# A change to a kernel

A Trainium2 kernel in raw Bass. Each change is traced through the code before it is run; then its result is given, and at the end why.

## The inputs

The reference program's inputs, by name, type and shape:

~~~text
L0_attn_a_x: float32 [2, 2048, 256]
L0_attn_a_wq: float32 [256, 48]
L0_attn_a_wk: float32 [256, 48]
L0_attn_a_wv: float32 [256, 256]
L0_attn_a_wo: float32 [256, 256]
L0_attn_a_head_dirs: float32 [16, 3]
L0_attn_a_scale: float32 [1]
L0_attn_b_w_qkv: float32 [768, 256]
L0_attn_b_b_qkv: float32 [768]
L0_attn_b_w_out: float32 [256, 256]
L0_attn_b_b_out: float32 [256]
L0_ffn_router_w: float32 [256, 8]
L0_ffn_router_b: float32 [8]
L0_ffn_expert_w: float32 [8, 256, 256]
L0_ffn_expert_b: float32 [8, 256]
~~~

## The kernel

This version passes the check below. Parts that the changes do not touch are left out, as marked.

~~~python
from contextlib import ExitStack
import numpy as np
import concourse.bass as bass
from concourse import mybir
F32 = mybir.dt.float32
BF16 = mybir.dt.bfloat16
ALU = mybir.AluOpType
ACT = mybir.ActivationFunctionType
AX = mybir.AxisListType.X
ds = bass.ds
P = 128
B, T, C, H = 2, 2048, 256, 16
HD = C // H
KC = C // P
NT = T // P
CH = 4
NCH = NT // CH
NTT = B * NT
CW = CH * P
NE = 8
BH = B * H
CHUNK_STEPS = 3
# ... lines 23 to 25 left out
A_TERMS = [(0, 0), (0, 1), (0, 2), (1, 0), (1, 1), (2, 0)]
A_D = 4
A_ROWS = A_D * len(A_TERMS)
A_K = A_ROWS + 3
# ... lines 30 to 38 left out
class Linked:
    def __init__(self, eng, sem, base=0):
        self.eng, self.sem, self.base, self.n = eng, sem, base, 0
    def __call__(self, ins):
        self.n += 1
        ins.then_inc(self.sem, 1)
        self.eng.wait_ge(self.sem, self.base + self.n)
def hybrid_kernel(nc, io):
    with ExitStack() as whole:
        def sb(name, shape, dt=F32, ctx=whole):
            return ctx.enter_context(nc.sbuf_tensor(name, shape, dt))
        def ps(name, shape, dt=F32, ctx=whole):
            return ctx.enter_context(nc.psum_tensor(name, shape, dt))
        VO = sb("VO", [P, BH, NT, HD])
# ... lines 53 to 59 left out
        VO_tiles = VO[:].rearrange("p (b h) t d -> p b h t d", b=B)
        parts_a = {s: nc.dram_tensor(f"parts_a_{s}", [BH, len(A_TERMS), A_D, T], BF16).ap() for s in "qk"}
        parts_b = {s: nc.dram_tensor(f"parts_b_{s}", [BH, 3, HD, T], BF16).ap() for s in "qk"}
        x_kept = nc.dram_tensor("x_kept", [B, T, C], F32).ap()
# ... lines 64 to 66 left out
        def chunk_stats(link, n, scratch):
            moments, meanvar, word = scratch
            nc.vector.memset(word[:], 0.0)
            for t in range(CH):
                last = nc.vector.bn_stats(moments[:, t, :], X[:, ds(n * CH + t, 1), :].rearrange("p a n -> p (a n)"))
            link(last)
            nc.vector.memset(word[:], 0.0)
            for t in range(CH):
                last = nc.vector.bn_aggr(meanvar[:, t, :], moments[:, t, :])
            link(last)
            nc.vector.tensor_scalar(MEAN[:, ds(n * CH, CH)], meanvar[:, :, 0], 1.0, None, ALU.mult)
            link(nc.vector.tensor_scalar(RS[:, ds(n * CH, CH)], meanvar[:, :, 1], LN_EPS, None, ALU.add))
        def normalise_tile(out, tile):
            return nc.vector.tensor_scalar(out, X[:, ds(tile, 1), :].rearrange("p a n -> p (a n)"),
                                           MEAN[:, ds(tile, 1)], RS[:, ds(tile, 1)], ALU.subtract, ALU.mult)
        def rstd_stage(name):
            with ExitStack() as ctx:
                rooted = ctx.enter_context(nc.semaphore(name + "_rooted"))
# ... lines 85 to 87 left out
                        nc.scalar.activation(RS[:], RS[:], ACT.Sqrt).then_inc(rooted, 1)
                    @block.vector
                    def _(dve):
                        dve.wait_ge(rooted, 1)
                        nc.vector.reciprocal(RS[:], RS[:])
        def load_stage():
            with ExitStack() as ctx:
                st = stats_scratch("ld", ctx)
# ... lines 96 to 114 stand in the diff
                    return ctx.enter_context(nc.semaphore("pa_" + name))
                wqk = sb("pa_wqk", [P, KC, 112], ctx=ctx)
                wv = sb("pa_wv", [P, KC, C], ctx=ctx)
# ... lines 118 to 124 stand in the diff
                part = [sb(f"pa_part{i}", [P, CW], BF16, ctx=ctx) for i in range(3)]
                psT = ps("pa_psT", [P, KC, CW], ctx=ctx)
                psV = ps("pa_psV", [P, CH, C], ctx=ctx)
                psQ = ps("pa_psQ", [P, CW], ctx=ctx)
                psZ = ps("pa_psZ", [P, CW], ctx=ctx)
                weights_in, normed, transposed, xnT_ready = sem("weights_in"), sem("normed"), sem("transposed"), sem("xnT_ready")
                v_ready, v_taken, q_ready, q_taken = sem("v_ready"), sem("v_taken"), sem("q_ready"), sem("q_taken")
                z_ready, z_taken, split, stored = sem("z_ready"), sem("z_taken"), sem("split"), sem("stored")
                with nc.Block() as block:
                    @block.sync
                    def _(sp):
                        sp.dma_start(wqk[:], io["wqk"].rearrange("(k p) n -> p k n", p=P)).then_inc(weights_in, 16)
                        sp.dma_start(wv[:], io["wv"].rearrange("(k p) n -> p k n", p=P)).then_inc(weights_in, 16)
                        sp.dma_start(spread[:], io["spread"]).then_inc(weights_in, 16)
                        sp.dma_start(qscale[:], io["qscale"]).then_inc(weights_in, 16)
                        n_store = 2 * len(A_TERMS)
                        with sp.Fori(0, B) as b:
                            with sp.Fori(0, NCH) as c:
                                sp.wait_ge(split, (b * NCH + c) * 3 + 3)
                                for s, half in (("q", 0), ("k", 1)):
                                    for j, terms in enumerate(A_TERMS):
                                        src = part[terms[half]][64 * half:64 * half + 64, :]
                                        dst = parts_a[s][ds(b * H, H), j, :, ds(c * CW, CW)]
                                        sp.dma_start(dst, src).then_inc(stored, 16)
# ... lines 149 to 165 stand in the diff
                                dve.wait_ge(z_taken, n * 3 + 3)
# ... lines 167 to 208 stand in the diff
            m0 = max(0, -(-(first_tile - strip) // CH))
            if m0 >= CH:
                return None
            moving = weights.rearrange("p (m j n) -> p m j n", j=CH, n=P)[:, m0:, strip, :]
            return nc.tensor.matmul(acc[32 * strip:32 * strip + 32, m0 * P:BANK], values, moving,
                                    start=stop[0], stop=stop[1], skip_group_check=True)
        def attention_a_stage():
            units1 = [(i, c, min(c + BANK, (i + 1) * P)) for i in range(NT) for c in range(0, (i + 1) * P, BANK)]
# ... lines 217 to 219 left out
            with ExitStack() as ctx:
                def sem(name):
                    return ctx.enter_context(nc.semaphore("aa_" + name))
                q1 = [sb(f"aa_q1_{i}", [P, T], BF16, ctx=ctx) for i in range(2)]
                k1 = [sb(f"aa_k1_{i}", [P, T], BF16, ctx=ctx) for i in range(2)]
                q2 = [sb(f"aa_q2_{i}", [P, T], BF16, ctx=ctx) for i in range(2)]
                k2 = [sb(f"aa_k2_{i}", [P, T], BF16, ctx=ctx) for i in range(2)]
# ... lines 227 to 237 left out
                mrow = sb("aa_mrow", [3 * NT, P], BF16, ctx=ctx)
                u = sb("aa_u", [P, BANK], ctx=ctx)
                rsum = sb("aa_rsum", [P, CH, CH], ctx=ctx)
                ps1 = [ps(f"aa_ps1_{i}", [P, BANK], ctx=ctx) for i in range(2)]
                ps2 = [ps(f"aa_ps2_{i}", [P, 2 * BANK], ctx=ctx) for i in range(2)]
                acc = ps("aa_acc", [P, BANK], ctx=ctx)
                psT = ps("aa_psT", [P, CH, P], ctx=ctx)
                psM = psT[:, 0, :].bitcast(BF16)[:, 0:P]
                u_view = psT[:].rearrange("p m (j e) -> p m j e", j=CH)
                masks_in, cleared, consts = sem("masks_in"), sem("cleared"), sem("consts")
                in1, in2 = [sem("in1_0"), sem("in1_1")], [sem("in2_0"), sem("in2_1")]
                ready1, taken1 = sem("ready1"), sem("taken1")
                ready2, exped = sem("ready2"), sem("exped")
                pv_done = sem("pv_done")
                split = sem("split")
                m_turned, m_row, m_in = sem("m_turned"), sem("m_row"), sem("m_in")
                v_copied, acc_copied = sem("v_copied"), sem("acc_copied")
                u_turned, normalised = sem("u_turned"), sem("normalised")
                summed, max_steps, clear_steps = sem("summed"), sem("max_steps"), sem("clear_steps")
                max_links, split_links = CH, 5
                def all_steps(eng, step):
                    step(0, 0, 0)
                    step(1, 1, 0)
                    with eng.Fori(1, BH // 2 - 1) as k:
# ... lines 262 to 269 left out
                with nc.Block() as block:
                    @block.sync
                    def _(sp):
                        sp.dma_start(masks[:], io["masks"].rearrange("m p n -> p m n")).then_inc(masks_in, 16)
                        sp.wait_ge(cleared, 1)
                        def load(head, q, k, done):
                            for side, dst in (("q", q), ("k", k)):
                                src = parts_a[side][ds(head, 1)].rearrange("a e r t -> (a e r) t")
                                sp.dma_start(dst[0:A_ROWS, :], src).then_inc(done, 16)
                        def load_max(head, par):
                            sp.wait_ge(m_row, head + 1)
                            sp.dma_start(q2[par][A_ROWS:A_K, :].rearrange("a (t n) -> a t n", n=P), mrow[:]).then_inc(m_in, 16)
                        for g in range(2):
                            load(g, q1[g], k1[g], in1[g])
                            load(g, q2[g], k2[g], in2[g])
                        load_max(0, 0)
                        for g in range(2):
                            sp.wait_ge(ready1, n1 * (g + 1))
                            load(g + 2, q1[g], k1[g], in1[g])
                        def step(s, par, half):
                            if has_head(s, 1):
                                load_max(s + 1, 1 - par)
                            if has_head(s, 4):
                                sp.wait_ge(ready1, n1 * (s + 3))
                                load(s + 4, q1[par], k1[par], in1[par])
                            if has_head(s, 2):
                                sp.wait_ge(ready2, n2 * (s + 1))
                                load(s + 2, q2[par], k2[par], in2[par])
                        with sp.Fori(0, BH // 2 - 2) as k:
                            step(k * 2, 0, k)
                            step(k * 2 + 1, 1, k)
                        for s in range(BH - 4, BH):
                            step(s, s % 2, s // 2)
# ... lines 303 to 312 stand in the diff
                            nc.vector.memset(v[:, :, HD], 1.0)
                        nc.vector.memset(mparts[:].bitcast(mybir.dt.uint32), 0)
                        nc.vector.memset(zeros[:], 0.0)
                        nc.vector.memset(rsum[:], 0.0).then_inc(cleared, 1)
                        dve.wait_ge(masks_in, 16)
                        nc.vector.tensor_copy(maskb[:], masks[:])
                        nc.vector.tensor_copy(identb[:], identf[:]).then_inc(consts, 1)
                        def normalise(head):
                            dve.wait_ge(u_turned, head + 1)
                            nc.vector.reciprocal(rsum[:], u_view[:, :, :, HD]).then_inc(summed, 1)
                            dve.wait_ge(summed, head + 1)
                            nc.vector.tensor_tensor(head_out(head), u_view[:, :, :, 0:HD],
                                                    rsum[:].unsqueeze(3).broadcast_to([P, CH, CH, HD]),
                                                    ALU.mult).then_inc(normalised, 1)
                        def maxima(head, before=None):
                            for n, (i, c0, c1) in enumerate(units1):
# ... lines 329 to 331 left out
                                if n == NORMALISE_AT and before is not None:
                                    normalise(before)
                            dve.wait_ge(taken1, head * n1 + n1)
                            steps = Linked(dve, max_steps, head * max_links)
                            for c in range(1, CH):
                                steps(nc.vector.tensor_tensor(pmax[:, 0, CH * c:], pmax[:, 0, CH * c:], pmax[:, c, CH * c:], ALU.max))
                            dve.wait_ge(split, head * split_links)
                            steps(nc.vector.tensor_scalar(negmax[:], pmax[:, 0, :], -1.0, None, ALU.mult))
                        maxima(0)
                        maxima(1)
                        def step(s, par, half):
                            before = None if at_first(s) else s - 1
                            if has_head(s, 2):
                                maxima(s + 2, before)
                            else:
                                normalise(before)
                        all_steps(dve, step)
                        normalise(BH - 1)
                    @block.gpsimd
                    def _(pool):
                        pool.wait_ge(cleared, 1)
                        def copy_values(head, par):
                            src = VO[:, ds(head, 1), :, :].rearrange("p a t d -> p (a t) d")
                            nc.gpsimd.tensor_copy(vst[par][:, :, 0:HD], src).then_inc(v_copied, 1)
                        def split_max(head):
                            pool.wait_ge(max_steps, head * max_links + max_links)
                            pool.wait_ge(m_turned, head)
                            high, mid, low = (mparts[:, i * NT:(i + 1) * NT] for i in range(3))
                            steps = Linked(pool, split, head * split_links)
                            steps(nc.gpsimd.tensor_tensor(high, negmax[:], zeros[:], ALU.add))
                            steps(nc.gpsimd.tensor_tensor(mrest[:], negmax[:], high, ALU.subtract))
                            steps(nc.gpsimd.tensor_tensor(mid, mrest[:], zeros[:], ALU.add))
                            steps(nc.gpsimd.tensor_tensor(mrest[:], mrest[:], mid, ALU.subtract))
                            steps(nc.gpsimd.tensor_tensor(low, mrest[:], zeros[:], ALU.add))
# ... lines 366 to 378 left out
                    def _(act):
                        def copy_acc(head):
                            act.wait_ge(pv_done, head * NT + NT)
                            act.wait_ge(u_turned, head)
                            nc.scalar.activation(u[:], acc[:], ACT.Copy).then_inc(acc_copied, 1)
                        def copy_max_row(head):
                            act.wait_ge(m_turned, head + 1)
                            act.wait_ge(m_in, head * 16)
                            nc.scalar.activation(mrow[:], psM[0:3 * NT, :], ACT.Copy).then_inc(m_row, 1)
                        copy_max_row(0)
                        def step(s, par, half):
                            for n, (i, c0, c1) in enumerate(units2):
# ... lines 391 to 403 left out
                    def _(pe):
                        pe.wait_ge(consts, 1)
                        last_unit = {i: n for n, (i, _, _) in enumerate(units2)}
# ... lines 407 to 412 left out
                        def scores1(head, par, n):
# ... lines 414 to 418 left out
                            masked(out, q1[par][:, i * P:(i + 1) * P], k1[par][:, c0:c1], mask).then_inc(ready1, 1)
                        def scores2(head, par, n):
# ... lines 421 to 424 left out
                            for b0 in range(base, c1, BANK):
# ... lines 426 to 430 left out
                                last = masked(out, k2[par][:, i * P:(i + 1) * P], q2[par][:, a0:b0 + BANK], mask)
# ... lines 432 to 443 left out
                        def turn_out(head):
                            pe.wait_ge(acc_copied, head + 1)
                            for m in range(CH):
                                last = nc.tensor.transpose(psT[:, m, :], u[:, m * P:(m + 1) * P], identf[:])
                            last.then_inc(u_turned, 1)
                        def turn_max(head):
                            pe.wait_ge(split, head * split_links + split_links)
# ... lines 451 to 456 left out
                        def step(s, par, half):
# ... lines 458 to 460 left out
                            for m, (i, c0, c1) in enumerate(units2):
# ... lines 462 to 489 left out
        def out_project_stage(name, w_name, b_name, load_x=False):
            with ExitStack() as ctx:
                def sem(n):
                    return ctx.enter_context(nc.semaphore(f"{name}_{n}"))
                w = sb(f"{name}_w", [P, KC, C], ctx=ctx)
                bias = sb(f"{name}_bias", [P, C], ctx=ctx)
                gathered = [sb(f"{name}_gathered{i}", [P, CH, C], ctx=ctx) for i in range(2)]
                oT = [sb(f"{name}_oT{i}", [P, KC, CW], ctx=ctx) for i in range(2)]
                st = stats_scratch(name, ctx)
                psT = [ps(f"{name}_psT{i}", [P, KC, CW], ctx=ctx) for i in range(2)]
# ... lines 500 to 503 left out
                def two_before(b, c):
                    return b * NCH + max(c - 1, 0)
                with nc.Block() as block:
                    @block.sync
                    def _(sp):
                        sp.dma_start(w[:], io[w_name].rearrange("(k p) n -> p k n", p=P)).then_inc(w_in, 16)
                        if b_name:
                            sp.dma_start(bias[:], io[b_name]).then_inc(w_in, 16)
                        if load_x:
                            for b in range(B):
                                sp.dma_start(X[:, b * NT:(b + 1) * NT, :], x_kept[b].rearrange("(t p) c -> p t c", p=P)).then_inc(x_back, 16)
                    @block.scalar
                    def _(act):
                        def gather(b, c):
                            act.wait_ge(turned, two_before(b, c))
                            for t in range(CH):
                                src = VO_tiles[:, ds(b, 1), :, c * CH + t, :].rearrange("p a h d -> p (a h) d")
                                last = nc.scalar.activation(gathered[c % 2][:, t, :].rearrange("p (h d) -> p h d", h=H), src, ACT.Copy)
                            last.then_inc(by_token, 1)
                        with act.Fori(0, B) as b:
                            for c in range(NCH):
                                gather(b, c)
                    @block.tensor
                    def _(pe):
                        def front(b, c):
                            n, par = b * NCH + c, c % 2
                            pe.wait_ge(oT_ready, two_before(b, c))
                            pe.wait_ge(by_token, n + 1)
                            for t in range(CH):
                                for k in range(KC):
                                    last = nc.tensor.transpose(psT[par][:, k, t * P:(t + 1) * P], gathered[par][:, t, k * P:(k + 1) * P], identf[:])
                            last.then_inc(turned, 1)
                        def back(b, c):
                            n, par = b * NCH + c, c % 2
                            pe.wait_ge(added, two_before(b, c))
                            pe.wait_ge(oT_ready, n + 1)
                            for t in range(CH):
                                for k in range(KC):
                                    last = nc.tensor.matmul(psY[par][:, t, :], oT[par][:, k, t * P:(t + 1) * P], w[:, k, :],
                                                            start=(k == 0), stop=(k == KC - 1))
                            last.then_inc(y_ready, 1)
                        pe.wait_ge(w_in, n_in)
                        with pe.Fori(0, B) as b:
                            front(b, 0)
                            for c in range(1, NCH):
                                front(b, c)
                                back(b, c - 1)
                            back(b, NCH - 1)
                    @block.vector
                    def _(dve):
                        def front(b, c):
                            n, par = b * NCH + c, c % 2
                            dve.wait_ge(y_ready, two_before(b, c))
                            dve.wait_ge(turned, n + 1)
                            nc.vector.tensor_copy(oT[par][:], psT[par][:]).then_inc(oT_ready, 1)
                        def back(b, c):
                            n = b * NCH + c
                            link = Linked(dve, stat_steps, n * (CHUNK_STEPS + (1 if b_name else 0)))
                            x_chunk = X[:, ds(n * CH, CH), :]
                            if b_name:
                                link(nc.vector.tensor_tensor(x_chunk, x_chunk, bias[:].unsqueeze(1).broadcast_to([P, CH, C]), ALU.add))
# ... lines 565 to 567 left out
                            chunk_stats(link, n, st)
                        dve.wait_ge(w_in, n_in)
                        with dve.Fori(0, B) as b:
                            front(b, 0)
                            if load_x:
                                dve.wait_ge(x_back, B * 16)
                            for c in range(1, NCH):
                                front(b, c)
                                back(b, c - 1)
                            back(b, NCH - 1)
        def ffn_stage(name):
            HALF = NE // 2
            with ExitStack() as ctx:
                def sem(n):
                    return ctx.enter_context(nc.semaphore(f"{name}_{n}"))
                ew = sb(f"{name}_ew", [P, KC, NE, C], ctx=ctx)
                eb = sb(f"{name}_eb", [NE, C], ctx=ctx)
                rw = sb(f"{name}_rw", [P, KC, NE], ctx=ctx)
                rb = sb(f"{name}_rb", [P, NE], ctx=ctx)
                countdown = sb(f"{name}_countdown", [P, NE], ctx=ctx)
                xn = sb(f"{name}_xn", [P, CH, C], ctx=ctx)
                xnT = [sb(f"{name}_xnT{i}", [P, KC, CW], ctx=ctx) for i in range(2)]
# ... lines 590 to 596 left out
                st = stats_scratch(name, ctx)
                psT = ps(f"{name}_psT", [P, KC, CW], ctx=ctx)
                psL = psT[:, 0, 0:CH * NE].rearrange("p (t e) -> p t e", e=NE)
                psG = psT[0:NE, 1, :].rearrange("p (t n) -> p t n", t=CH)
                psB = ps(f"{name}_psB", [P, CH, C], ctx=ctx)
                psE = [ps(f"{name}_psE{i}", [P, HALF, C], ctx=ctx) for i in range(2)]
                w_in, normed, turned, xnT_ready = sem("w_in"), sem("normed"), sem("turned"), sem("xnT_ready")
# ... lines 604 to 607 left out
                n_chunks, units = B * NCH, 2 * CH
                router_links, x_links = 10, 1 + CH * NE + CHUNK_STEPS
# ... lines 610 to 615 left out
                with nc.Block() as block:
                    @block.sync
                    def _(sp):
                        for k in range(KC):
                            sp.dma_start(ew[:, k, :, :], io["expert_w"][:, k * P:(k + 1) * P, :].rearrange("e p d -> p e d")).then_inc(w_in, 16)
                        sp.dma_start(eb[:], io["expert_b"]).then_inc(w_in, 16)
                        sp.dma_start(rw[:], io["router_w"].rearrange("(k p) n -> p k n", p=P)).then_inc(w_in, 16)
                        sp.dma_start(rb[:], io["router_b"]).then_inc(w_in, 16)
                        sp.dma_start(countdown[:], io["countdown"]).then_inc(w_in, 16)
                    @block.scalar
                    def _(act):
                        def copy_turned(n, par):
                            act.wait_ge(turned, n + 1)
                            nc.scalar.activation(xnT[par][:], psT[:], ACT.Copy).then_inc(xnT_ready, 1)
                        def chunk(n, par, more):
# ... lines 631 to 633 left out
                            nc.scalar.activation(gateT[:], psG, ACT.Copy).then_inc(gateT_ready, 1)
                            if more:
                                copy_turned(n + 1, 1 - par)
                        copy_turned(0, 0)
                        with act.Fori(0, n_chunks // 2 - 1) as k:
# ... lines 639 to 643 left out
                    def _(pe):
                        pe.wait_ge(w_in, 96)
                        def turn(n):
                            for t in range(CH):
                                pe.wait_ge(normed, n * CH + (t + 1))
                                for k in range(KC):
                                    last = nc.tensor.transpose(psT[:, k, t * P:(t + 1) * P], xn[:, t, k * P:(k + 1) * P], identf[:])
                            last.then_inc(turned, 1)
                        def expert_unit(n, par, u):
# ... lines 653 to 655 left out
                            for pair in range(0, HALF, 2):
                                for k in range(KC):
                                    e = half * HALF + pair
                                    last = nc.tensor.matmul(psE[u % 2][:, pair:pair + 2, :], xnT[par][:, k, t * P:(t + 1) * P],
                                                            ew[:, k, e:e + 2, :], start=(k == 0), stop=(k == KC - 1))
                            last.then_inc(e_ready, 1)
                        def chunk(n, par, more):
                            pe.wait_ge(xnT_ready, n + 1)
                            for t in range(CH):
                                for k in range(KC):
                                    last = nc.tensor.matmul(psL[:, t, :], xnT[par][:, k, t * P:(t + 1) * P], rw[:, k, :],
                                                            start=(k == 0), stop=(k == KC - 1))
# ... lines 668 to 679 left out
                            for u in range(3, units):
                                if u == 5 and more:
                                    turn(n + 1)
                                expert_unit(n, par, u)
                        turn(0)
                        chunk(0, 0, True)
                        chunk(1, 1, True)
                        with pe.Fori(1, n_chunks // 2 - 1) as k:
# ... lines 688 to 692 left out
                    def _(dve):
                        dve.wait_ge(w_in, 96)
                        def normalise(n):
                            dve.wait_ge(turned, n)
                            for t in range(CH):
                                normalise_tile(xn[:, t, :], n * CH + t).then_inc(normed, 1)
                        def route(n):
                            link = Linked(dve, router_steps, n * router_links)
                            dve.wait_ge(logits_ready, n + 1)
                            link(nc.vector.tensor_tensor(logit[:], psL, over_tokens(rb[:]), ALU.add))
                            link(nc.vector.tensor_reduce(top[:], logit[:], AX, ALU.max))
                            nc.vector.tensor_tensor(logit[:], logit[:], over_experts(top[:]), ALU.subtract).then_inc(shifted, 1)
                            dve.wait_ge(exped, n + 1)
                            link(nc.vector.tensor_reduce(total[:], prob[:], AX, ALU.add))
                            link(nc.vector.reciprocal(total[:], total[:]))
                            link(nc.vector.tensor_tensor(prob[:], prob[:], over_experts(total[:]), ALU.mult))
                            link(nc.vector.tensor_reduce(top[:], prob[:], AX, ALU.max))
                            link(nc.vector.tensor_tensor(hit[:], prob[:], over_experts(top[:]), ALU.is_equal))
                            link(nc.vector.tensor_tensor(hit[:], hit[:], over_tokens(countdown[:]), ALU.mult))
                            link(nc.vector.tensor_reduce(top[:], hit[:], AX, ALU.max))
                            link(nc.vector.tensor_tensor(hit[:], hit[:], over_experts(top[:]), ALU.is_equal))
                            nc.vector.tensor_tensor(gate[:], hit[:], prob[:], ALU.mult).then_inc(gated, 1)
                            dve.wait_ge(gated, n + 1)
                        def chunk(n, more):
                            route(n)
                            link = Linked(dve, x_steps, n * x_links)
                            for u in range(units):
                                t, half = u // 2, u % 2
                                if u == 2:
                                    dve.wait_ge(bias_ready, n + 1)
                                    x_chunk = X[:, ds(n * CH, CH), :]
                                    link(nc.vector.tensor_tensor(x_chunk, psB[:], x_chunk, ALU.add))
                                dve.wait_ge(e_ready, n * units + (u + 1))
                                x_tile = X[:, ds(n * CH + t, 1), :].rearrange("p a n -> p (a n)")
                                for e in range(HALF):
                                    g = half * HALF + e
                                    link(nc.vector.scalar_tensor_tensor(x_tile, psE[u % 2][:, e, :], gate[:, t, g:g + 1],
                                                                        x_tile, ALU.mult, ALU.add))
                                if u == 3 and more:
                                    normalise(n + 1)
                            chunk_stats(link, n, st)
                        normalise(0)
# ... lines 735 to 737 left out
        def project_b_stage():
            with ExitStack() as ctx:
                def sem(name):
                    return ctx.enter_context(nc.semaphore("pb_" + name))
                HB = 2 * C // P
                w = sb("pb_w", [P, KC, 3 * C], ctx=ctx)
                bias = sb("pb_bias", [P, 3 * C], ctx=ctx)
                xn = sb("pb_xn", [P, CH, C], ctx=ctx)
                xnT = sb("pb_xnT", [P, KC, CW], ctx=ctx)
# ... lines 747 to 749 left out
                rest = sb("pb_rest", [P, HB, CW], ctx=ctx)
                part = [sb(f"pb_part{i}", [P, HB, CW], BF16, ctx=ctx) for i in range(3)]
                psT = ps("pb_psT", [P, KC, CW], ctx=ctx)
                psQK = [ps(f"pb_psQK{i}", [P, 2 * C], ctx=ctx) for i in range(2)]
                psR = ps("pb_psR", [P, HB, CW], ctx=ctx)
                psV = psT[:].rearrange("p k (t n) -> p (k t) n", n=C)
                w_in, normed, turned, xnT_ready = sem("w_in"), sem("normed"), sem("turned"), sem("xnT_ready")
                qk_ready, qk_taken, v_ready, v_taken = sem("qk_ready"), sem("qk_taken"), sem("v_ready"), sem("v_taken")
                squared, summed, rooted, norm_steps = sem("squared"), sem("summed"), sem("rooted"), sem("norm_steps")
                unit_ready, unit_turned, x_stored = sem("unit_ready"), sem("unit_turned"), sem("x_stored")
                high, rested, mid, rested2, low, stored = (sem(x) for x in ("high", "rested", "mid", "rested2", "low", "stored"))
# ... lines 761 to 765 left out
                with nc.Block() as block:
                    @block.sync
                    def _(sp):
                        sp.dma_start(w[:], io["w_qkv"].rearrange("(k p) n -> p k n", p=P)).then_inc(w_in, 16)
                        sp.dma_start(bias[:], io["b_qkv"]).then_inc(w_in, 16)
                        for b in range(B):
                            sp.dma_start(x_kept[b].rearrange("(t p) c -> p t c", p=P), X[:, b * NT:(b + 1) * NT, :]).then_inc(x_stored, 16)
                        with sp.Fori(0, B) as b:
                            with sp.Fori(0, NCH) as c:
                                n = b * NCH + c
                                for i, made in enumerate((high, mid, low)):
                                    sp.wait_ge(made, n + 1)
                                    for blk in range(HB):
                                        side, heads = "qk"[blk // 2], (blk % 2) * (H // 2)
                                        dst = parts_b[side][ds(b * H + heads, H // 2), i, :, ds(c * CW, CW)]
                                        sp.dma_start(dst, part[i][:, blk, :]).then_inc(stored, 16)
                        sp.wait_ge(stored, B * NCH * n_stores * 16)
                        sp.wait_ge(x_stored, B * 16)
                    @block.scalar
                    def _(act):
                        def beside(b, front, back):
                            if front is not None:
                                n = b * NCH + front
                                act.wait_ge(turned, n + 1)
                                nc.scalar.activation(xnT[:], psT[:], ACT.Copy).then_inc(xnT_ready, 1)
                            if back is not None:
# ... lines 792 to 795 left out
                                act.wait_ge(stored, m * (n_stores * 16))
                                nc.scalar.activation(part[0][:], psR[:], ACT.Copy).then_inc(high, 1)
# ... lines 798 to 801 left out
                            if back is not None:
                                act.wait_ge(rested, m + 1)
                                nc.scalar.activation(part[1][:], rest[:], ACT.Copy).then_inc(mid, 1)
                        batches(act, beside)
                    @block.gpsimd
                    def _(pool):
                        with pool.Fori(0, B * NCH) as n:
                            pool.wait_ge(mid, n + 1)
                            nc.gpsimd.tensor_tensor(part[2][:], rest[:], part[1][:], ALU.subtract).then_inc(low, 1)
                    @block.tensor
                    def _(pe):
                        pe.wait_ge(w_in, 32)
                        def beside(b, front, back):
                            if front is not None:
                                n = b * NCH + front
                                pe.wait_ge(v_taken, n * CH)
                                for t in range(CH):
                                    pe.wait_ge(normed, n * CH + (t + 1))
# ... lines 820 to 822 left out
                                pe.wait_ge(xnT_ready, n + 1)
# ... lines 824 to 835 left out
                                last.then_inc(v_ready, 1)
# ... lines 837 to 847 left out
                    def _(dve):
                        dve.wait_ge(w_in, 32)
                        def beside(b, front, back):
                            if front is not None:
                                n = b * NCH + front
                                dve.wait_ge(turned, n)
                                for t in range(CH):
                                    normalise_tile(xn[:, t, :], n * CH + t).then_inc(normed, 1)
# ... lines 856 to 858 left out
                            if front is not None:
                                dve.wait_ge(unit_turned, b * NCH + (front - 1 if front > 0 else 0))
# ... lines 861 to 863 left out
                            if back is not None:
                                dve.wait_ge(high, m + 1)
                                dve.wait_ge(low, m)
                                nc.vector.tensor_tensor(rest[:], psR[:], part[0][:], ALU.subtract).then_inc(rested, 1)
                            if front is not None:
                                dve.wait_ge(v_ready, n + 1)
                                for t in range(CH):
                                    dst = VO_tiles[:, ds(b, 1), :, front * CH + t, :].rearrange("p a h d -> p (a h) d")
                                    nc.vector.tensor_tensor(dst, psV[:, t, :].rearrange("p (h d) -> p h d", h=H),
                                                            bias[:, 2 * C:].rearrange("p (h d) -> p h d", h=H), ALU.add).then_inc(v_taken, 1)
                        def unit_vectors(n, qk):
                            link = Linked(dve, norm_steps, n * 2)
# ... lines 876 to 885 left out
        def attention_b_stage():
# ... lines 887 to 893 left out
            with ExitStack() as ctx:
                def sem(name):
                    return ctx.enter_context(nc.semaphore("ab_" + name))
# ... lines 897 to 909 left out
                psT = ps("ab_psT", [P, CH, P], ctx=ctx)
# ... lines 911 to 928 left out
                with nc.Block() as block:
# ... lines 930 to 1003 left out
                    def _(dve):
# ... lines 1005 to 1041 left out
                        def step(head, has_next):
# ... lines 1043 to 1058 left out
                            link = Linked(dve, out_steps, head * out_links)
# ... lines 1060 to 1076 left out
                    def _(act):
                        def pair_of(p):
                            return f[:, 2 * p:2 * p + 2, :].rearrange("p a t -> p (a t)")
                        with act.Fori(0, BH) as h:
                            for p in range(PAIRS):
                                act.wait_ge(squared, h * PAIRS + (p + 1))
                                nc.scalar.activation(pair_of(p), pair_of(p), ACT.Abs_reciprocal_sqrt, bias=1.0, scale=-1.0).then_inc(rooted, 1)
# ... lines 1084 to 1087 left out
                            def log_pair(p):
                                act.wait_ge(halved, h * PAIRS + (p + 1))
                                nc.scalar.activation(pair_of(p), pair_of(p), ACT.Ln, bias=1.0, scale=2.0).then_inc(logged, 1)
# ... lines 1091 to 1110 left out
        with ExitStack() as ctx:
            out_done = ctx.enter_context(nc.semaphore("out_done"))
            with nc.Block() as block:
                @block.sync
                def _(sp):
# ... lines 1116 to 1118 left out
                    sp.wait_ge(out_done, 16 * B)
        x_place.close()
def device_inputs(inputs):
# ... lines 1122 to 1124 left out
    wqk = np.zeros((C, 112), f)
    wqk[:, 0:48], wqk[:, 64:112] = wq, wk
    spread = np.zeros((112, P), f)
# ... lines 1128 to 1132 left out
    qscale = np.ones((P, 1), f)
# ... lines 1134 to 1148 left out
def program(nc, arrays):
    io = {n: nc.dram_tensor(f"in_{n}", a.shape, mybir.dt.from_np(a.dtype), kind="ExternalInput").ap()
          for n, a in arrays.items()}
    io["out"] = nc.dram_tensor("out_0", (B, T, C), F32, kind="ExternalOutput").ap()
# ... lines 1153 to 1161 left out
~~~

## The check

Each version is built for the chip and then run in the instruction-level simulator with its race detector on. The run must end, and the outputs must be finite and agree with the reference within bounds. A version can fail by a data race, a semaphore race, a deadlock, NaN or inf, wrong values, a read of memory that it has not written, or a refusal by the build. The simulator fills memory that was never written with NaN and refuses most reads of bytes that still belong to an earlier tile.

## Change 1, to the kernel above

~~~diff
--- before.py
+++ after.py
@@ -96,19 +96,21 @@
                 x_in = ctx.enter_context(nc.semaphore("x_in"))
                 consts_in = ctx.enter_context(nc.semaphore("consts_in"))
                 steps = ctx.enter_context(nc.semaphore("ld_steps"))
+                second_in = ctx.enter_context(nc.semaphore("second_in"))
                 with nc.Block() as block:
                     @block.sync
                     def _(sp):
                         for b in range(B):
                             sp.dma_start(X[:, b * NT:(b + 1) * NT, :],
-                                         io["x"][b].rearrange("(t p) c -> p t c", p=P)).then_inc(x_in, 16)
+                                         io["x"][b].rearrange("(t p) c -> p t c", p=P)).then_inc(x_in if b == 0 else second_in, 16)
                         sp.dma_start(identf[:], io["ident"]).then_inc(consts_in, 16)
                         sp.wait_ge(consts_in, 16)
                     @block.vector
                     def _(dve):
-                        dve.wait_ge(x_in, 16 * B)
-                        with dve.Fori(0, B * NCH) as c:
-                            chunk_stats(Linked(dve, steps, c * CHUNK_STEPS), c, st)
+                        for b, batch_in in enumerate((x_in, second_in)):
+                            dve.wait_ge(batch_in, 16)
+                            with dve.Fori(b * NCH, (b + 1) * NCH) as c:
+                                chunk_stats(Linked(dve, steps, c * CHUNK_STEPS), c, st)
         def project_a_stage():
             with ExitStack() as ctx:
                 def sem(name):
@@ -118,7 +120,7 @@
                 spread = sb("pa_spread", [112, P], ctx=ctx)
                 qscale = sb("pa_qscale", [P, 1], ctx=ctx)
                 xn = sb("pa_xn", [P, CH, C], ctx=ctx)
-                xnT = sb("pa_xnT", [P, KC, CW], ctx=ctx)
+                xnT = [sb(f"pa_xnT{i}", [P, KC, CW], ctx=ctx) for i in range(2)]
                 qk3 = sb("pa_qk3", [112, CW], ctx=ctx)
                 z = sb("pa_z", [P, CW], ctx=ctx)
                 rest = sb("pa_rest", [P, CW], ctx=ctx)
@@ -149,17 +151,21 @@
                         sp.wait_ge(stored, B * NCH * n_store * 16)
                     @block.vector
                     def _(dve):
+                        def normalise(n):
+                            dve.wait_ge(transposed, n)
+                            for t in range(CH):
+                                normalise_tile(xn[:, t, :], n * CH + t).then_inc(normed, 1)
                         with dve.Fori(0, B) as b:
-                            with dve.Fori(0, NCH) as c:
+                            normalise(b * NCH)
+                            for c in range(NCH):
                                 n = b * NCH + c
-                                dve.wait_ge(transposed, n)
-                                for t in range(CH):
-                                    normalise_tile(xn[:, t, :], n * CH + t).then_inc(normed, 1)
+                                if c + 1 < NCH:
+                                    normalise(n + 1)
                                 dve.wait_ge(q_ready, n + 1)
                                 nc.vector.tensor_copy(qk3[:], psQ[0:112, :]).then_inc(q_taken, 1)
                                 dve.wait_ge(v_ready, n + 1)
                                 for t in range(CH):
-                                    dst = VO_tiles[:, ds(b, 1), :, ds(c * CH + t, 1), :].rearrange("p a h t d -> p (a h) (t d)")
+                                    dst = VO_tiles[:, ds(b, 1), :, c * CH + t, :].rearrange("p a h d -> p (a h) d")
                                     nc.vector.tensor_copy(dst, psV[:, t, :].rearrange("p (h d) -> p h d", h=H)).then_inc(v_taken, 1)
                                 dve.wait_ge(z_taken, n * 3 + 2)
                                 nc.vector.tensor_tensor(rest[:], z[:], part[0][:], ALU.subtract).then_inc(split, 1)
@@ -167,42 +173,55 @@
                                 nc.vector.tensor_tensor(part[2][:], rest[:], part[1][:], ALU.subtract).then_inc(split, 2)
                     @block.scalar
                     def _(act):
+                        def copy_turned(n, par):
+                            act.wait_ge(transposed, n + 1)
+                            nc.scalar.activation(xnT[par][:], psT[:], ACT.Copy).then_inc(xnT_ready, 1)
                         act.wait_ge(weights_in, 64)
-                        with act.Fori(0, B * NCH) as n:
-                            act.wait_ge(transposed, n + 1)
-                            act.wait_ge(v_ready, n)
-                            nc.scalar.activation(xnT[:], psT[:], ACT.Copy).then_inc(xnT_ready, 1)
-                            act.wait_ge(z_ready, n + 1)
-                            act.wait_ge(stored, n * (2 * len(A_TERMS) * 16))
-                            nc.scalar.activation(z[:], psZ[:], ACT.Copy, scale=qscale[:]).then_inc(z_taken, 1)
-                            act.wait_ge(z_taken, n * 3 + 1)
-                            nc.scalar.activation(part[0][:], z[:], ACT.Copy).then_inc(z_taken, 1)
-                            act.wait_ge(split, n * 3 + 1)
-                            nc.scalar.activation(part[1][:], rest[:], ACT.Copy).then_inc(z_taken, 1)
+                        with act.Fori(0, B) as b:
+                            act.wait_ge(v_ready, b * NCH)
+                            copy_turned(b * NCH, 0)
+                            for c in range(NCH):
+                                n = b * NCH + c
+                                if c + 1 < NCH:
+                                    act.wait_ge(v_ready, n)
+                                    copy_turned(n + 1, (c + 1) % 2)
+                                act.wait_ge(z_ready, n + 1)
+                                act.wait_ge(stored, n * (2 * len(A_TERMS) * 16))
+                                nc.scalar.activation(z[:], psZ[:], ACT.Copy, scale=qscale[:]).then_inc(z_taken, 1)
+                                act.wait_ge(z_taken, n * 3 + 1)
+                                nc.scalar.activation(part[0][:], z[:], ACT.Copy).then_inc(z_taken, 1)
+                                act.wait_ge(split, n * 3 + 1)
+                                nc.scalar.activation(part[1][:], rest[:], ACT.Copy).then_inc(z_taken, 1)
                     @block.tensor
                     def _(pe):
-                        pe.wait_ge(weights_in, 64)
-                        with pe.Fori(0, B * NCH) as n:
+                        def turn(n):
                             pe.wait_ge(xnT_ready, n)
                             for t in range(CH):
-                                pe.wait_ge(normed, n * CH + t + 1)
+                                pe.wait_ge(normed, n * CH + (t + 1))
                                 for k in range(KC):
                                     last = nc.tensor.transpose(psT[:, k, t * P:(t + 1) * P], xn[:, t, k * P:(k + 1) * P], identf[:])
                             last.then_inc(transposed, 1)
-                            pe.wait_ge(xnT_ready, n + 1)
-                            pe.wait_ge(q_taken, n)
-                            for k in range(KC):
-                                last = nc.tensor.matmul(psQ[0:112, :], wqk[:, k, :], xnT[:, k, :], start=(k == 0), stop=(k == KC - 1))
-                            last.then_inc(q_ready, 1)
-                            pe.wait_ge(v_taken, n * CH)
-                            for t in range(CH):
+                        pe.wait_ge(weights_in, 64)
+                        with pe.Fori(0, B) as b:
+                            turn(b * NCH)
+                            for c in range(NCH):
+                                n, tokens = b * NCH + c, xnT[c % 2]
+                                pe.wait_ge(xnT_ready, n + 1)
+                                pe.wait_ge(q_taken, n)
                                 for k in range(KC):
-                                    last = nc.tensor.matmul(psV[:, t, :], xnT[:, k, t * P:(t + 1) * P], wv[:, k, :],
-                                                            start=(k == 0), stop=(k == KC - 1))
-                            last.then_inc(v_ready, 1)
-                            pe.wait_ge(q_taken, n + 1)
-                            pe.wait_ge(z_taken, n * 3)
-                            nc.tensor.matmul(psZ[:], spread[:], qk3[:], start=True, stop=True).then_inc(z_ready, 1)
+                                    last = nc.tensor.matmul(psQ[0:112, :], wqk[:, k, :], tokens[:, k, :], start=(k == 0), stop=(k == KC - 1))
+                                last.then_inc(q_ready, 1)
+                                if c + 1 < NCH:
+                                    turn(n + 1)
+                                pe.wait_ge(q_taken, n + 1)
+                                pe.wait_ge(z_taken, n * 3)
+                                nc.tensor.matmul(psZ[:], spread[:], qk3[:], start=True, stop=True).then_inc(z_ready, 1)
+                                pe.wait_ge(v_taken, n * CH)
+                                for t in range(CH):
+                                    for k in range(KC):
+                                        last = nc.tensor.matmul(psV[:, t, :], tokens[:, k, t * P:(t + 1) * P], wv[:, k, :],
+                                                                start=(k == 0), stop=(k == KC - 1))
+                                last.then_inc(v_ready, 1)
         def head_out(head):
             return VO[:, ds(head, 1), :, :].rearrange("p a (m j) d -> p (a m) j d", j=CH)
         def times_values(acc, strip, values, weights, first_tile, stop):
@@ -303,10 +322,11 @@
                     @block.vector
                     def _(dve):
                         link = Linked(dve, clear_steps)
-                        for stack in q1 + k1 + q2:
+                        for stack in k2:
                             nc.vector.memset(stack[:].bitcast(mybir.dt.uint32), 0)
+                        for stack in q1 + k1:
+                            link(nc.vector.memset(stack[:].bitcast(mybir.dt.uint32), 0))
                         for stack in k2:
-                            link(nc.vector.memset(stack[:].bitcast(mybir.dt.uint32), 0))
                             nc.vector.memset(stack[0:A_K, :], 1.0)
                         for v in vst:
                             link(nc.vector.memset(v[:], 0.0))
~~~

### Trace

1. The hunks in order.
 - Load stage: new semaphore `second_in`; batch 0's DMA of `X` counts on `x_in`, batch 1's on `second_in`; the vector loop is split by batch.
 - `pa_xnT` becomes two buffers.
 - Project A, vector: `normalise(n)` is a helper, issued one chunk ahead; the `VO_tiles` index becomes static in `c`.
 - Project A, scalar: `copy_turned(n, par)` runs one chunk ahead into `xnT[par]`; the waits on `v_ready` move.
 - Project A, tensor: `turn(n)` runs one chunk ahead; the order is now Q, turn(n+1), Z, V.
 - Attention A, vector: the clears change from `q1 + k1 + q2` (unlinked) and `k2` (linked) to `k2` (unlinked) and `q1 + k1` (linked), then `stack[0:A_K, :]` of `k2` set to 1.0.

2. Load stage. Does a chunk read `X` before its DMA lands? b=0 waits `x_in` >= 16 and covers chunks 0 to 3, tiles 0 to 15. b=1 waits `second_in` >= 16 and covers chunks 4 to 7, tiles 16 to 31. The DMAs write `X[:, 0:16]` and `X[:, 16:32]`. One DMA per semaphore, so 16 means all landed, as the Trainium skill's DMA page says. `Linked` bases are c*3, giving 0, 3, ..., 21 with three links each, continuous over the two loops. Closed.

3. Is `xnT` overwritten while in use? For c in 0..2 the scalar engine waits `v_ready` >= n, then writes `xnT[(c+1)%2]` for chunk n+1. The last reader of that buffer is chunk n-1, whose V matmuls are its final use and bring `v_ready` to n. For n=0 there is no reader. For n=2 the target is `xnT[1]`, last read by chunk 1, and `v_ready` >= 2 covers it. At b=1, `v_ready` >= 4 precedes the copy into `xnT[0]`; chunk 3's V is past, and chunk 2's with it. Closed.

4. Is `psT` overwritten while in use? `turn(n+1)` waits `xnT_ready` >= n+1, the copy of chunk n out of `psT`. At b=1, `turn(4)` waits for 4, which the four copies of batch 0 provide. Is `xn`? `normalise(n+1)` waits `transposed` >= n+1, so chunk n has been turned. `normed` reaches n*4+4 after chunk n and `turn` waits n*4+1 to n*4+4. Closed.

5. Is there a cycle among the engines? Trip n=0: vector normalises 0; PE turns 0; scalar copies into `xnT[0]`; PE does Q(0), `q_ready`=1. Vector waits `transposed` >= 1, normalises 1, then takes Q. PE turns 1 and needs `xnT_ready` 1 and `normed` 8, both available. Scalar needs `v_ready` >= 0 and `transposed` 2, copies chunk 1, then waits `z_ready` 1. PE waits `q_taken` 1, which vector gives independently of Z; Z(0) issues, then V(0). Vector waits `v_ready` 1, copies V, then waits `z_taken` 2.
 Middle trip n=2: scalar waits `v_ready` 2, from V(1), which waits `v_taken` 4, given by vector in trip 0. Z(2) waits `z_taken` 6, all of scalar's trip 1; that needs `split` 4, from vector's trip 1 after V(1). No circle.
 Last, n=7: no turn and no copy ahead; Z(7) waits `z_taken` 21 and V(7) waits `v_taken` 28. Totals come out right.

6. `qk3`, `psQ`, `psZ`, `part`. Vector rewrites `qk3` for n+1 after `q_ready` n+2, whose matmul follows Z(n) on PE; matmuls complete in program order per the skill's TensorE page. `psQ` is guarded by `q_taken` >= n, `psZ` by `z_taken` >= n*3. `part[0]` is written after `stored` >= n*192, the 12 stores of 16 of each earlier chunk, and parts 1 and 2 follow it by the `z_taken`/`split` chain. `xnT` is fp32 SBUF and legal for ScalarE writes and PE reads. It grows by 4 KiB per partition, a small growth.

7. Attention A, order of the clears. `k2` zero memset, then four linked memsets of `q1` and `k1`, each waited, then the 1.0 memset over `k2[0:27]`. Can the ones land before the zeros? VectorE is strict FIFO, and the waited memset of `q1` was issued behind both `k2` memsets, so the same link pattern as `bn_stats` covers them. `cleared` comes at the end of the sequence, and both DMA loads and Pool wait on it. Four links now replace the two on `k2`; the counting in `Linked` adapts itself. Whether any left-out line waits on `clear_steps` by number is not printed.

8. Which stacks are still cleared? Before: `q1`, `k1`, `q2`, `k2`. After: `k2`, `q1`, `k1`. `q2` appears in no clear. Who then writes `aa_q2_0` and `aa_q2_1`? `load` writes `dst[0:A_ROWS, :]`, A_ROWS = 4*6 = 24, so partitions 0 to 23. `load_max` writes `q2[par][A_ROWS:A_K, :]`, partitions 24 to 26. Partitions 27 to 127 have no writer in the printed lines.

9. Are those partitions read? `last = masked(out, k2[par][:, i * P:(i + 1) * P], q2[par][:, a0:b0 + BANK], mask)` passes all 128 partitions as the moving operand. The first score of head 0 thus contracts over K=128. Do the zeros in `k2` rows 27 to 127 make the rest harmless? Only for finite contents; zero times NaN is NaN. The bytes lie after the `q1` and `k1` stacks, 16 KiB into this stage's space, which either no one wrote or the tensors of closed stages such as `pa_*` wrote. In the first case they are NaN; in the second they belong to an earlier tensor and the read is refused. Could the body of `masked`, left out, narrow the partitions? It receives the full slices also for `q1` and `k1`, whose clear was kept; nothing printed narrows them.

10. Weighing. The Project A and load reorderings hold, their riskiest access being the copy into `xnT[(c+1)%2]`, closed by `act.wait_ge(v_ready, n)`. The missing clear of `q2` is met on every schedule at the first second-pass score. It shows as a read of bytes not written under that name, ahead of any NaN reaching an output. The forecast is a failure by an uninitialised or stale read, with NaN as the next most likely form.

Verdict before the run: it reads memory that it has not written, or goes out of bounds (chance of passing: 5 in 100).

### Result

The version read memory that it had not written, or went out of bounds.

~~~text
RuntimeError: Attempt to read data for sbuf tensor aa_q2_0 (id: 31) accessed memory that's potentially conflicting with
  - pa_qk3 (line 49, 
~~~

## Trying a fix

Steps 8 and 9 found this. The message's `aa_q2_0` (id 31) is the uncleared stack; `pa_qk3`, created through `sb` at line 49, is step 9's closed-stage tensor. The message is cut there. Both `q2` stacks must rejoin a clear ahead of `cleared`.

~~~diff
--- before.py
+++ after.py
@@ -323,5 +323,5 @@
                     def _(dve):
                         link = Linked(dve, clear_steps)
-                        for stack in k2:
+                        for stack in k2 + q2:
                             nc.vector.memset(stack[:].bitcast(mybir.dt.uint32), 0)
                         for stack in q1 + k1:
~~~

Both `q2` stacks are zeroed over all 128 partitions before the linked clears of `q1` and `k1`, so `cleared` comes behind them and the loads into rows 0 to 26 follow. No link, count or buffer is added. The remaining risk is a second fault hidden so far: a left-out line counting `clear_steps`, or the race detector on the ones written over `k2`. Step 7 makes the risk on the ones written over `k2` small. Chance of passing: 91 in 100.

The patched version passed the check.

The pass confirms that the missing clear of `q2` was the only failure this check met; the patched version was not run on a chip. The patch cures the fault, covers `aa_q2_1` as well as `aa_q2_0`, and gives up nothing of the change but the dropped clear. The load and Project A hunks passed only together with the rest, so no run tested any of them alone.

## Why change 1 failed

The rule that decides is the check's: the simulator refuses most reads of bytes that still belong to an earlier tile, this matmul operand's among them. Before the change, `for stack in q1 + k1 + q2` protected these rows by writing all 128 partitions of `q2` ahead of `cleared`.

A chip would be exposed too (not run): the `k2` rows 27 to 127 are zero, but fp32 values left in those bytes are read as bf16. Their low halves can have any bit pattern, NaN and inf among them, and zero times those is NaN.

The trace in hindsight. Step 8 decided it, by counting the writers of `q2`. Step 9 left open whether the bytes were unwritten or belonged to a closed stage; the message settles that for the second. Step 9 also rested on the left-out body of `masked`, and the refusal agrees with its full-partition reading. The failing run stopped in attention A, so it did not certify steps 2 to 6 by itself, but the patched version keeps those reordered stages unchanged and passed. Step 7's open doubt about `clear_steps` showed no fault in that run, which kept the same links.

To carry over. When a change reshuffles the loops that clear padded matmul operands, list the buffers cleared before and after, and for each one dropped compare the partitions its remaining writers fill with those its readers take.
